# A change to a kernel

A Trainium2 kernel in raw Bass. Each change is traced through the code before it is run; then its result is given, and at the end why.

## The kernel

This version passes the check below. Parts that the changes do not touch are left out, as marked.

~~~python
from contextlib import ExitStack
import concourse.bass as bass
from concourse import mybir
F32 = mybir.dt.float32
F32R = mybir.dt.float32r
ALU = mybir.AluOpType
ACT = mybir.ActivationFunctionType
AX_X = mybir.AxisListType.X
P = 128
B, T, D = 4, 512, 320
L = 2
J, C = 1601, 192
H, DH = 20, 16
F = 4 * D
EPS = 1e-5
HG = 4
G = H // HG
TT = T // P
KC = 3
DC = [(c * P, min(P, D - c * P)) for c in range(KC)]
CC = C // 2
JP = J + 1
JT = (J + P - 1) // P
JN = [(n, min(512, JP - n)) for n in range(0, JP, 512)]
FM = F // P
RING = 3
DRING = 4
QK_RING = 3
class Attn:
    def __init__(self, keys, key_rows, units, unit_at, stage, slot0, kt0, num0):
        self.keys = keys
        self.kt = len(key_rows)
        self.key_rows = key_rows
        self.units = units
        self.unit_at = unit_at
        self.mt_at = self.kt - 1
        self.stage = stage
        self.slots = 4 * self.kt + 2
        self.slot0, self.kt0, self.num0 = slot0, kt0, num0
    def turn_slot(self, g):
        if isinstance(g, int):
            return self.slot0 + (0 if g == 0 else g * self.slots - 1)
        return g * self.slots + (self.slot0 - 1)
    def bank_at(self, g):
        return g * (4 + 2 * len(self.units)) + (POS[self.stage] + 2 * len(self.units))
def spread(n, kt, first, last):
    at = [0] * kt
    for i in range(n):
        at[first + i * (last - first + 1) // n] += 1
    return at
HALF = 802
SELF_UNITS = [(h, (q, q + 1), 0, T) for h in range(HG) for q in range(0, TT, 2)]
CROSS_UNITS = [(h, (q,), n, min(HALF, JP - n)) for h in range(HG) for q in range(TT) for n in (0, HALF)]
SELF = Attn(T, [P] * TT, SELF_UNITS, spread(len(SELF_UNITS), TT, 1, 3), "max1", 0, 0, 0)
CROSS = Attn(JP, [min(P, J - k * P) for k in range(JT)], CROSS_UNITS, spread(len(CROSS_UNITS), JT, 2, 11),
             "max2", G * SELF.slots, G * SELF.kt, G)
SLOTS = G * (SELF.slots + CROSS.slots)
KTS = G * (SELF.kt + CROSS.kt)
GROUPS = 2 * G
KT_CREDIT = 2 + TT
assert SELF.slots % RING == 0 and CROSS.slots % RING == 0 and SELF.kt0 % 2 == 0 and CROSS.kt0 % 2 == 0
STAGES = [("t1", KC, 1, 0), ("q1", KC, 1, 0), ("k1", KC, 1, 0), ("v1", TT, 1, 3),
# ... lines 63 to 66 left out
POS, COUNT, WIDTH, SKIP = {}, {}, {}, {}
BANKS = 0
for _name, _n, _w, _skip in STAGES:
    POS[_name], COUNT[_name], WIDTH[_name], SKIP[_name] = BANKS, _n, _w, _skip
    BANKS += _n * _w + _skip
assert BANKS % DRING == 0 and all(POS[s] % DRING == 0 for s in ("max1", "max2", "ff1"))
def done(stage, i=None):
    return POS[stage] + (COUNT[stage] if i is None else i + 1) * WIDTH[stage]
def begin(stage, i):
    return POS[stage] + (i + 1) * WIDTH[stage]
def step(stage, i):
    return WIDTH[stage] + (SKIP[stage] if i == COUNT[stage] - 1 else 0)
KEY_JOBS = [(c, n, cols) for n, cols in JN for c in range(KC)]
ROW_JOBS = [(c, 0, T) for c in range(KC)]
QK0 = {"q1": 0, "k1": KC, "q2": 2 * KC, "k2": 3 * KC}
QK_TILES = 3 * KC + len(KEY_JOBS)
assert QK_TILES % QK_RING == 0
STACK = {"q": (0, 1, 0), "k": (0, 0, 1)}
K_ROWS = 3 * DH
Q_ROWS = 64
STAGE_DMAS = 4
STORE_DMAS = 3
SMALL = ["q1", "k1", "v1", "q2"]
def blocks_kernel(nc, x, ctx_in, w, out):
    es = ExitStack()
    with es:
        def sb(name, shape, dt=F32):
            return es.enter_context(nc.sbuf_tensor(name, shape, dt))
        def sem(name):
            return es.enter_context(nc.semaphore(name))
# ... lines 97 to 101 left out
        brow = sb("brow", [P, 3, D])
        gcol = sb("gcol", [P, 3, 2, KC])
        b1col = sb("b1col", [P, 2, FM])
        X = sb("X", [P, TT, D])
        HN = sb("HN", [P, TT, D])
        hT = sb("hT", [P, KC, T])
        stats = sb("stats", [P, TT, 6])
        mv = sb("mv", [P, TT, 2])
        rstd = sb("rstd", [P, 2, TT])
        CT = sb("CT", [P, JT, C])
        cT_OA = sb("cT_OA", [P, 2 * JP])
        cT = cT_OA[0:CC, :].rearrange("p (c n) -> p c n", c=2)
        OA = cT_OA[:, 0:(G + 1) * T].rearrange("p (g n) -> p g n", g=G + 1)
        V_uT = sb("V_uT", [P, FM * T])
        V = V_uT[:, 0:JT * D].rearrange("p (k n) -> p k n", k=JT)
        uT = V_uT[:, :].rearrange("p (m n) -> p m n", m=FM)
        KS = sb("KS", [P, 2, 2, JP], F32R)
        QS = sb("QS", [P, 2, HG, T], F32R)
        VS = sb("VS", [P, 2, JT, HG, 32])
        ET = sb("ET", [P, 2, HG, T])
        QK = ET[:, :, :, :].rearrange("p a h n -> p (a h) n")
        OU = sb("OU", [P, T])
        RD = sb("RD", [P, TT, HG])
        mx = sb("mx", [P, TT, HG, 2])
        nm = sb("nm", [P, TT, HG])
        MS = sb("MS", [P, TT, 2, 2, 2])
        MT = sb("MT", [2 * HG, T])
# ... lines 129 to 131 left out
        pd = [es.enter_context(nc.psum_tensor(f"pd{i}", [P, 2, 512], F32)) for i in range(DRING // 2)]
        pr = [es.enter_context(nc.psum_tensor(f"pr{i}", [P, 512], F32)) for i in range(RING)]
        po = es.enter_context(nc.psum_tensor("po", [P, 512], F32))
        def bank(pos):
            return pd[(pos % DRING) // 2][:, pos % 2, :]
        def split_tile(q, part, rows, cols):
            return QK[0:rows, 2 * (q % QK_RING) + part, 0:cols]
        scr = {k: nc.dram_tensor("scr_" + k, (H, Q_ROWS if k[0] == "q" else K_ROWS, JP if k == "k2" else T), F32,
# ... lines 140 to 145 left out
        x_in = sem("x_in")
        ctx_loaded = sem("ctx_loaded")
        wff1_in = [sem(f"wff1_in{i}") for i in range(2)]
        bank_ready = sem("bank_ready")
        bank_free = sem("bank_free")
        slot_ready = sem("slot_ready")
        slot_free = sem("slot_free")
        high_ready = sem("high_ready")
        stored = [sem(f"stored{i}") for i in range(QK_RING)]
        stats_done = sem("stats_done")
# ... lines 156 to 159 left out
        bias_done = sem("bias_done")
        staged = sem("staged")
        vals_staged = sem("vals_staged")
        keys_done = sem("keys_done")
# ... lines 164 to 167 left out
        x_stored = sem("x_stored")
        passed = sem("passed")
        block = es.enter_context(nc.Block())
        def alone(eng):
            eng.sem_inc(passed, 1)
        def pairs(eng, group):
            with eng.Fori(0, G // 2) as i:
                group(i * 2, 0)
                group(i * 2 + 1, 1)
            group(G - 1, 0)
        W_LOADS = 4 * KC + 2 * HG + 2 + 3 + 6 * KC + 2
# ... lines 179 to 181 left out
        CONSTS = 6
        @block.sync
        def _(sp):
            sp.dma_start(out.rearrange("b (s p) d -> (b s) (p d)", p=32),
                         x.rearrange("b (s p) d -> (b s) (p d)", p=32)).then_inc(x_copied, 16)
            for s in stored:
                sp.sem_inc(s, 16 * STORE_DMAS)
            sp.sem_inc(max_in, 32)
            sp.wait_ge(x_copied, 16)
            sp.wait_ge(consts, CONSTS)
            ones = CT[0:2, :, :].rearrange("p t c -> p (t c)")[:, 0:JP]
            for par in range(2):
                for pair in range(2):
                    for e in (0, 64):
                        sp.dma_start(KS[e + 3 * DH:e + 3 * DH + 2, par, pair, :].bitcast(F32), ones
                                     ).then_inc(ones_in, 16)
            sp.wait_ge(zeroed, len(cleared))
            for k in ("q1", "q2"):
                for h in (0, H // 2):
                    sp.dma_start(scr[k][h:h + H // 2, K_ROWS:Q_ROWS, :].rearrange("h r n -> r h n"),
                                 V_uT[0:Q_ROWS - K_ROWS, :].rearrange("p (h n) -> p h n", h=H // 2)
                                 ).then_inc(ones_in, 16)
            sp.wait_ge(ones_in, 16 * 12)
            with sp.Fori(0, L) as l:
                def load(dst, src):
                    sp.dma_start(dst, src).then_inc(w_in, 16)
                def layer(name):
                    a = w[name]
                    return a[bass.ds(l, 1)].rearrange(
                        "l " + " ".join("abc"[:len(a.shape) - 1]) + " -> (l a) " + " ".join("bc"[:len(a.shape) - 2]))
# ... lines 212 to 229 left out
                with sp.Fori(0, B) as b:
                    it = l * B + b
                    entry = out[bass.ds(b, 1)].rearrange("b (t p) d -> p (b t) d", p=P)
                    sp.dma_start(X[:, :, :], entry).then_inc(x_in, 16)
                    full = (JT - 1) * P
                    sp.dma_start(CT[:, 0:JT - 1, :], ctx_in[bass.ds(b, 1), 0:full, :].rearrange(
                        "b (t p) c -> p (b t) c", p=P)).then_inc(ctx_loaded, 16)
                    sp.dma_start(CT[0:J - full, JT - 1, :], ctx_in[bass.ds(b, 1), full:J, :].rearrange(
                        "b p c -> (b p) c")).then_inc(ctx_loaded, 16)
                    def store(kind, jobs):
                        for i, (c, n0, cols) in enumerate(jobs):
                            q, (r, m) = QK0[kind] + i, DC[c]
                            sp.wait_ge(bank_free, it * BANKS + DRING + done(kind, i))
                            for k, part in enumerate(STACK[kind[0]]):
                                sp.dma_start(scr[kind][r // DH:(r + m) // DH, k * DH:(k + 1) * DH, n0:n0 + cols],
                                             split_tile(q, part, m, cols)).then_inc(stored[q % QK_RING], 16)
                    def wait_stored(tiles):
                        for s in range(QK_RING):
                            n = (tiles - s + QK_RING - 1) // QK_RING
                            sp.wait_ge(stored[s], it * (16 * STORE_DMAS * QK_TILES // QK_RING) + 16 * STORE_DMAS * (1 + n))
                            alone(sp)
                    def attention(a, qs, ks):
                        def group(g, par):
                            sp.wait_ge(keys_done, it * KTS + g * a.kt + (KT_CREDIT + a.kt0 - a.kt))
                            for e in range(2):
                                sp.dma_start(KS[64 * e:64 * e + K_ROWS, par, :, 0:a.keys].bitcast(F32),
                                             ks[bass.ds(g * HG + e, HG // 2, 2), :, :].rearrange("h r n -> r h n")
                                             ).then_inc(staged, 16)
                                sp.dma_start(QS[64 * e:64 * e + Q_ROWS, par, e::2, :].bitcast(F32),
                                             qs[bass.ds(g * HG + e, HG // 2, 2), :, :].rearrange("h r n -> r h n")
                                             ).then_inc(staged, 16)
                            sp.wait_ge(slot_free, it * SLOTS + RING + 1 + a.turn_slot(g))
                            for e in range(2):
                                r = 64 * e + K_ROWS
                                sp.dma_start(QS[r:r + 2, par, e::2, :].bitcast(F32), MT[4 * e:4 * e + 4, :]
                                             ).then_inc(max_in, 16)
                        group(0, 0)
                        with sp.Fori(0, G // 2) as i:
                            group(i * 2 + 1, 1)
                            group(i * 2 + 2, 0)
# ... lines 270 to 273 left out
                    store("q2", ROW_JOBS)
                    store("k2", KEY_JOBS)
                    wait_stored(QK_TILES)
                    attention(CROSS, scr["q2"], scr["k2"])
                    with sp.Fori(0, FM // 2) as i:
                        for a in range(2):
                            m = i * 2 + a
                            sp.wait_ge(bank_ready, it * BANKS + m * 2 + (POS["ff1"] - 2))
                            for v in range(2):
                                for c, (r, rows) in enumerate(DC):
                                    sp.dma_start(wff1[0:rows, a, c, v, :],
                                                 w["ff_w1"][bass.ds(l, 1), r:r + rows, bass.ds(m * P + v * F, P)
                                                            ].rearrange("l p n -> (l p) n")).then_inc(wff1_in[a], 16)
                    sp.wait_ge(bank_free, it * BANKS + DRING + BANKS)
                    sp.dma_start(entry, X[:, :, :]).then_inc(x_stored, 16)
                    sp.wait_ge(x_stored, it * 16 + 16)
                    alone(sp)
        @block.gpsimd
        def _(pool):
            gp = nc.gpsimd
            for t in cleared:
                gp.memset(t, 0.0).then_inc(zeroed, 1)
            pool.sem_inc(vals_staged, 1)
            gp.memset(minus_half[:, :], -0.5).then_inc(consts, 1)
            gp.memset(OU[:, :], 1.0).then_inc(consts, 1)
            gp.memset(CT[:, :, :], 1.0).then_inc(consts, 1)
            pool.wait_ge(zeroed, len(cleared))
            gp.affine_select(out=ident[:, :], in_=ident[:, :], compare_op=ALU.not_equal, fill=1.0,
                             base=0, pattern=[[-1, P]], channel_multiplier=1).then_inc(consts, 1)
            of_head = sel[:, :].rearrange("p (a m) -> p a m", a=HG)
            gp.affine_select(out=of_head, in_=of_head, compare_op=ALU.not_equal, fill=1.0,
                             base=-DH, pattern=[[-32, HG], [0, 32]], channel_multiplier=1).then_inc(consts, 1)
            gp.memset(VS[:, :, :, :, DH:DH + 1], 1.0).then_inc(consts, 1)
            with pool.Fori(0, L) as l:
                pool.wait_ge(w_in, l * (16 * W_LOADS) + 16 * W_LOADS)
                alone(pool)
                with pool.Fori(0, B) as b:
                    it = l * B + b
                    def norm_scale(i):
                        pool.wait_ge(mean_done, it * (3 * TT) + TT * (i + 1))
                        alone(pool)
                        gp.tensor_scalar(rstd[:, 0, :], mv[:, :, 1], EPS, None, ALU.add).then_inc(var_done, 1)
                        pool.wait_ge(var_done, it * 3 + i + 1)
                        gp.tensor_tensor(rstd[:, 1, :], rstd[:, 0, :], minus_half[:, :], ALU.pow
                                         ).then_inc(rstd_done, 1)
                        pool.wait_ge(norm_done, it * (3 * TT) + TT * (i + 1))
                        for t in range(TT):
                            gp.tensor_tensor(X[:, t, :], X[:, t, :], brow[:, i, :], ALU.add).then_inc(bias_done, 1)
                    def attention(a, stage):
                        def stage_values(g, par):
                            pool.wait_ge(keys_done, it * KTS + g * a.kt + (KT_CREDIT + a.kt0 - a.kt))
                            alone(pool)
                            for k in range(0, a.kt, 4):
                                n = min(4, a.kt - k)
                                ins = gp.tensor_copy(VS[:, par, k:k + n, :, 0:DH],
                                                     V[:, k:k + n, bass.ds(g * (HG * DH), HG * DH)].rearrange(
                                                         "p k (h d) -> p k h d", h=HG))
                            ins.then_inc(vals_staged, 1)
                        pool.wait_ge(bank_free, it * BANKS + DRING + done(stage))
                        alone(pool)
                        pairs(pool, stage_values)
                    norm_scale(0)
                    attention(SELF, "v1")
                    norm_scale(1)
                    attention(CROSS, "v2")
                    norm_scale(2)
        @block.scalar
        def _(act):
            act.sem_inc(slot_free, RING)
            act.sem_inc(sums_out, 1)
            with act.Fori(0, L) as l:
                act.wait_ge(w_in, l * (16 * W_LOADS) + 16 * W_LOADS)
                with act.Fori(0, B) as b:
                    it = l * B + b
                    def high(kind, jobs, scale):
                        for i, (c, n0, cols) in enumerate(jobs):
                            q, m = QK0[kind] + i, DC[c][1]
                            act.wait_ge(bank_ready, it * BANKS + done(kind, i))
                            act.wait_ge(stored[q % QK_RING], it * (16 * STORE_DMAS * QK_TILES // QK_RING) + 16 * STORE_DMAS * (1 + q // QK_RING))
                            nc.scalar.activation(split_tile(q, 0, m, cols).bitcast(F32R),
                                                 bank(POS[kind] + i)[0:m, 0:cols], ACT.Copy, scale=scale
                                                 ).then_inc(high_ready, 1)
                    def attention(a):
                        def turn(g, r, slot, skip=0):
                            act.wait_ge(max_in, it * (32 * GROUPS) + g * 32 + 32 * (a.num0 + 1))
                            act.wait_ge(slot_ready, it * SLOTS + slot + 1)
                            nc.scalar.copy(MT[:, :], pr[r % RING][0:2 * HG, :]).then_inc(slot_free, 1 + skip)
                        def group(g, par, last=False):
                            r, slot = 1, g * a.slots + (a.slot0 + 1)
                            for k, m in enumerate(a.key_rows):
                                act.wait_ge(keys_done, it * KTS + g * a.kt + (a.kt0 + k + KT_CREDIT - 1))
                                for h in range(HG):
                                    act.wait_ge(slot_ready, it * SLOTS + slot + 1)
                                    skip = last and k == a.kt - 1 and h == HG - 1
                                    nc.scalar.activation(ET[0:m, (par * a.kt + k) % 2, h, :], pr[r % RING][0:m, :],
                                                         ACT.Exp).then_inc(slot_free, 2 if skip else 1)
                                    r, slot = r + 1, slot + 1
                                if k == a.mt_at and not last:
                                    turn(g + 1, r, slot, skip=1)
                            act.wait_ge(keys_done, it * KTS + g * a.kt + (a.kt0 + a.kt + KT_CREDIT))
                            act.wait_ge(bank_free, it * BANKS + (a.bank_at(g) + 4 + DRING))
                            nc.scalar.copy(OU[:, :], po[:, :]).then_inc(sums_out, 1)
                        turn(0, 0, a.slot0)
                        with act.Fori(0, G // 2) as i:
                            group(i * 2, 0)
                            group(i * 2 + 1, 1)
                        group(G - 1, 0, last=True)
                    high("q1", ROW_JOBS, DH ** -0.5)
                    high("k1", ROW_JOBS, 1.0)
                    attention(SELF)
                    high("q2", ROW_JOBS, DH ** -0.5)
                    high("k2", KEY_JOBS, 1.0)
                    attention(CROSS)
                    with act.Fori(0, FM // 2) as i:
                        for j in range(2):
                            m = i * 2 + j
                            act.wait_ge(bank_ready, it * BANKS + m * 2 + (POS["ff1"] + 1))
                            act.wait_ge(bank_free, it * BANKS + m * 2 + (POS["ff1"] + DRING - 2))
                            nc.scalar.activation(ET[:, 0, j, :], bank(2 * j), ACT.Gelu,
                                                 bias=b1col[:, 1, bass.ds(m, 1)]).then_inc(gate_done, 1)
        @block.vector
        def _(dve):
            v = nc.vector
            dve.sem_inc(bank_free, DRING)
            with dve.Fori(0, L) as l:
                dve.wait_ge(w_in, l * (16 * W_LOADS) + 16 * W_LOADS)
                alone(dve)
                with dve.Fori(0, B) as b:
                    it = l * B + b
                    def normalise(i):
                        for t in range(TT):
                            v.bn_stats(stats[:, t, :], X[:, t, :]).then_inc(stats_done, 1)
                        for t in range(TT):
                            dve.wait_ge(stats_done, it * (3 * TT) + TT * i + t + 1)
                            alone(dve)
                            v.bn_aggr(mv[:, t, :], stats[:, t, :]).then_inc(mean_done, 1)
                        dve.wait_ge(rstd_done, it * 3 + i + 1)
                        for t in range(TT):
                            v.tensor_scalar(HN[:, t, :], X[:, t, :], mv[:, t, 0:1], rstd[:, 1, t:t + 1],
                                            ALU.subtract, ALU.mult).then_inc(norm_done, 1)
                        stage = f"t{i + 1}"
                        for c, (r, m) in enumerate(DC):
                            dve.wait_ge(bank_ready, it * BANKS + done(stage, c))
                            v.tensor_scalar(hT[0:m, c, :], bank(POS[stage] + c)[0:m, :], gcol[0:m, i, 0, c:c + 1],
                                            gcol[0:m, i, 1, c:c + 1], ALU.mult, ALU.add
                                            ).then_inc(bank_free, step(stage, c))
                    def low(kind, jobs, scale):
                        for i, (c, n0, cols) in enumerate(jobs):
                            q, m = QK0[kind] + i, DC[c][1]
                            dve.wait_ge(high_ready, it * QK_TILES + q + 1)
                            v.scalar_tensor_tensor(split_tile(q, 1, m, cols), bank(POS[kind] + i)[0:m, 0:cols],
                                                   scale, split_tile(q, 0, m, cols), ALU.mult, ALU.subtract
                                                   ).then_inc(bank_free, step(kind, i))
                    def take_values(stage, rows, groups):
                        dve.wait_ge(vals_staged, it * GROUPS + groups + 1)
                        for k, m in enumerate(rows):
                            dve.wait_ge(bank_ready, it * BANKS + done(stage, k))
                            v.tensor_copy(V[0:m, k, :], bank(POS[stage] + k)[0:m, 0:D]
                                          ).then_inc(bank_free, step(stage, k))
                    def attention(a):
                        def maxima(g, at):
                            for u, (h, qts, n0, cols) in enumerate(a.units):
                                dve.wait_ge(bank_ready, it * BANKS + at + (2 * u + 2))
                                both = pd[u % 2]
                                if a is SELF:
                                    v.reduce_max(mx[:, qts[0]:qts[0] + 2, h, 0], both[:, :, 0:cols], AX_X
                                                 ).then_inc(bank_free, 2)
                                else:
                                    v.reduce_max(mx[:, qts[0], h, n0 // HALF:n0 // HALF + 1],
                                                 both[:, :, :].rearrange("p a n -> p (a n)")[:, 0:cols], AX_X
                                                 ).then_inc(bank_free, 2)
                            dve.wait_ge(bank_free, it * BANKS + at + (2 * len(a.units) + DRING))
                            by_parity = nm[:, :, :].rearrange("p t (b e) -> p t e b", e=2)
                            v.tensor_reduce(nm[:, :, :], mx[:, :, :, 0:1 if a is SELF else 2], AX_X, ALU.max,
                                            negate=True).then_inc(max_steps, 1)
                            dve.wait_ge(max_steps, it * (3 * GROUPS) + g * 3 + (3 * a.num0 + 1))
                            v.tensor_copy(MS[:, :, :, 0, :].bitcast(F32R), by_parity).then_inc(max_steps, 1)
                            dve.wait_ge(max_steps, it * (3 * GROUPS) + g * 3 + (3 * a.num0 + 2))
                            v.tensor_tensor(MS[:, :, :, 1, :], by_parity, MS[:, :, :, 0, :], ALU.subtract
                                            ).then_inc(max_steps, 1)
                        def divide(g, at):
                            dve.wait_ge(bank_ready, it * BANKS + at + 2)
                            v.reciprocal(RD[:, :, :].rearrange("p t h -> p (t h)"), pd[0][:, 0, 0:TT * HG]
                                         ).then_inc(bank_free, 2)
                            dve.wait_ge(bank_ready, it * BANKS + at + 4)
                            dst = OA[:, G, :] if g is G else OA[:, bass.ds(g, 1), :].rearrange("p g n -> p (g n)")
                            v.tensor_tensor(dst, pd[1][:, 0, :], OU[:, :], ALU.mult).then_inc(bank_free, 2)
                        maxima(0, POS[a.stage])
                        with dve.Fori(0, G - 1) as i:
                            divide(i, a.bank_at(i))
                            maxima(i + 1, a.bank_at(i) + 4)
                        divide(G - 1, a.bank_at(G - 1))
                        divide(G, a.bank_at(G - 1) + 4)
                    def add_to_x(stage, biases):
                        for t in range(TT):
                            dve.wait_ge(bias_done, it * (3 * TT) + TT * biases + t + 1)
                            dve.wait_ge(bank_ready, it * BANKS + done(stage, t))
                            v.tensor_tensor(X[:, t, :], bank(POS[stage] + t)[:, 0:D], X[:, t, :], ALU.add
                                            ).then_inc(bank_free, step(stage, t))
                        dve.wait_ge(bank_free, it * BANKS + DRING + done(stage))
                        alone(dve)
# ... lines 475 to 483 left out
                    for c in range(2):
                        for i, (n0, cols) in enumerate(JN):
                            j = c * len(JN) + i
                            dve.wait_ge(bank_ready, it * BANKS + done("tc", j))
                            if n0 + cols > J:
                                v.tensor_copy(cT[:, c, J:JP], bank(POS["tc"] + j)[0:CC, J - 1 - n0:J - n0])
# ... lines 490 to 497 left out
                    with dve.Fori(0, FM // 2) as i:
                        for j in range(2):
# ... lines 500 to 502 left out
                            v.scalar_tensor_tensor(uT[:, bass.ds(m, 1), :].rearrange("p m n -> p (m n)"),
                                                   bank(2 * j + 1), b1col[:, 0, bass.ds(m, 1)], ET[:, 0, j, :],
                                                   ALU.add, ALU.mult).then_inc(bank_free, 2)
                    add_to_x("ff2", 2)
        @block.tensor
        def _(pe):
            mm = nc.tensor.matmul
            pe.sem_inc(keys_done, KT_CREDIT)
            pe.wait_ge(zeroed, len(cleared))
            pe.wait_ge(consts, CONSTS)
            pe.wait_ge(ones_in, 16 * 12)
            with pe.Fori(0, L) as l:
                pe.wait_ge(w_in, l * (16 * W_LOADS) + 16 * W_LOADS)
                alone(pe)
                with pe.Fori(0, B) as b:
                    it = l * B + b
                    def turn_norm(i):
                        stage = f"t{i + 1}"
                        for c, (r, m) in enumerate(DC):
                            pe.wait_ge(bank_free, it * BANKS + begin(stage, c))
                            alone(pe)
                            for t in range(TT):
                                if c == 0:
                                    pe.wait_ge(norm_done, it * (3 * TT) + TT * i + t + 1)
                                ins = nc.tensor.transpose(bank(POS[stage] + c)[0:m, t * P:(t + 1) * P],
                                                          HN[:, t, r:r + m], ident[:, :])
                            ins.then_inc(bank_ready, step(stage, c))
                    def project(kind):
                        for c, (r, m) in enumerate(DC):
                            pe.wait_ge(bank_free, it * BANKS + begin(kind, c))
                            for k in range(KC):
                                ins = mm(bank(POS[kind] + c)[0:m, :], wsq[kind][:, k, r:r + m], hT[:, k, :],
                                         start=k == 0, stop=k == KC - 1)
                            ins.then_inc(bank_ready, step(kind, c))
                    def attention(a):
                        def unit(par, u, at):
                            h, qts, n0, cols = a.units[u]
                            pe.wait_ge(bank_free, it * BANKS + at + (2 * u + 2))
                            if a is SELF:
                                parts = [(q, j, 0, cols) for j, q in enumerate(qts)]
                            else:
                                parts = [(qts[0], 0, n0, 512), (qts[0], 1, n0 + 512, cols - 512)]
                            for q, j, n, width in parts:
                                ins = mm(pd[u % 2][:, j, 0:width], QS[:, par, h, q * P:(q + 1) * P],
                                         KS[:, par, h // 2, n:n + width], start=True, stop=True)
                            ins.then_inc(bank_ready, 2)
                        def turn_max(g, r, slot, skip=0):
                            pe.wait_ge(slot_free, it * SLOTS + slot + 1)
                            pe.wait_ge(max_steps, it * (3 * GROUPS) + g * 3 + 3 * (a.num0 + 1))
                            for q in range(TT):
                                ins = mm(pr[r % RING][0:2 * HG, q * P:(q + 1) * P],
                                         MS[:, q, :, :, :].rearrange("p e a b -> p (e a b)"), ident[:, :],
                                         start=True, stop=True)
                            ins.then_inc(slot_ready, 1 + skip)
                        def weigh(g, par, k):
                            m = a.key_rows[k]
                            for h in range(HG):
                                n = 4 * (k + 1)
                                if h == 0:
                                    pe.wait_ge(slot_free, it * SLOTS + g * a.slots + (a.slot0 + 1 + n + RING))
                                ins = mm(po[32 * h:32 * h + 32, :], VS[0:m, par, k, h, :],
                                         ET[0:m, (par * a.kt + k) % 2, h, :], start=k == 0, stop=k == a.kt - 1)
                            ins.then_inc(keys_done, 1)
                        def turn_divisors(g, at):
                            pe.wait_ge(sums_out, it * GROUPS + g + (a.num0 + 1))
                            pe.wait_ge(bank_free, it * BANKS + at + 2)
                            for q in range(TT):
                                ins = mm(pd[0][:, 0, q * HG:(q + 1) * HG], OU[:, q * P:(q + 1) * P], sel[:, ::32],
                                         start=True, stop=True)
                            ins.then_inc(bank_ready, 2)
                        def spread_reciprocals(at):
                            pe.wait_ge(bank_free, it * BANKS + at + (DRING + 2))
                            for q in range(TT):
                                for h in range(HG):
                                    ins = mm(pd[1][32 * h:32 * h + 32, 0, q * P:(q + 1) * P],
                                             RD[:, q, h:h + 1].to_broadcast([P, 32]), ident[:, :],
                                             start=True, stop=True)
                            ins.then_inc(bank_ready, 2)
                        def group(g, par, last=False):
                            r, slot, u = 1, g * a.slots + (a.slot0 + 1), 0
                            at = a.bank_at(g)
                            if not last:
                                nxt = g + 1
                            pe.wait_ge(max_in, it * (32 * GROUPS) + g * 32 + 32 * (a.num0 + 2))
                            for k, m in enumerate(a.key_rows):
                                for h in range(HG):
                                    pe.wait_ge(slot_free, it * SLOTS + slot + 1)
                                    skip = last and k == a.kt - 1 and h == HG - 1
                                    mm(pr[r % RING][0:m, :], KS[:, par, h // 2, k * P:k * P + m], QS[:, par, h, :],
                                       start=True, stop=True).then_inc(slot_ready, 2 if skip else 1)
                                    r, slot = r + 1, slot + 1
                                    if k == 0 and h == 2:
                                        turn_divisors(g, at)
                                if k == 1:
                                    spread_reciprocals(at)
                                if not last:
                                    if u == 0 and a.unit_at[k]:
                                        pe.wait_ge(staged, it * (16 * STAGE_DMAS * GROUPS) + nxt * (16 * STAGE_DMAS)
                                                   + 16 * STAGE_DMAS * (a.num0 + 1))
                                    for _ in range(a.unit_at[k]):
                                        unit(1 - par, u, at + 4)
                                        u += 1
                                if k == 1:
                                    pe.wait_ge(vals_staged, it * GROUPS + g + (a.num0 + 2))
                                if k:
                                    weigh(g, par, k - 1)
                                if k == a.mt_at and not last:
                                    turn_max(nxt, r, slot, skip=1)
                            weigh(g, par, a.kt - 1)
                            if last:
                                turn_divisors(G, at + 4)
                                spread_reciprocals(at + 4)
                        pe.wait_ge(staged, it * (16 * STAGE_DMAS * GROUPS) + 16 * STAGE_DMAS * (a.num0 + 1))
                        for u in range(len(a.units)):
                            unit(0, u, POS[a.stage])
# ... lines 618 to 622 left out
                    def project_out(kind):
                        pe.wait_ge(bank_free, it * BANKS + (DRING + POS[kind]))
                        for t in range(TT):
                            pe.wait_ge(bank_free, it * BANKS + begin(kind, t))
                            for g in range(G):
                                ins = mm(bank(POS[kind] + t)[:, 0:D], OA[:, g + 1, t * P:(t + 1) * P], wo[kind][:, g, :],
                                         start=g == 0, stop=g == G - 1)
                            ins.then_inc(bank_ready, step(kind, t))
                    turn_norm(0)
                    pe.wait_ge(bank_free, it * BANKS + (DRING + done("t1")))
                    project("q1")
                    project("k1")
                    for t in range(TT):
                        pe.wait_ge(bank_free, it * BANKS + begin("v1", t))
                        for k in range(KC):
                            ins = mm(bank(POS["v1"] + t)[:, 0:D], hT[:, k, t * P:(t + 1) * P], wsq["v1"][:, k, :],
                                     start=k == 0, stop=k == KC - 1)
                        ins.then_inc(bank_ready, step("v1", t))
                    attention(SELF)
                    project_out("o1")
# ... lines 643 to 691 left out
_W = ["n1_g", "n1_b", "q1", "k1", "v1", "o1_w", "o1_b", "n2_g", "n2_b", "q2", "k2", "v2", "o2_w", "o2_b",
      "n3_g", "n3_b", "ff_w1", "ff_b1", "ff_w2", "ff_b2"]
def kernel(**inputs):
# ... lines 695 to 703 left out
    aps = {name: nc.dram_tensor(name, a.shape, mybir.dt.from_np(a.dtype), kind="ExternalInput").ap()
           for name, a in arrays.items()}
    out = nc.dram_tensor("out_dram", (B, T, D), F32, kind="ExternalOutput").ap()
# ... lines 707 to 709 left out
~~~

## The check

Each version is built for the chip and then run in the instruction-level simulator with its race detector on. The run must end, and the outputs must be finite and agree with the reference within bounds. A version can fail by a data race, a semaphore race, a deadlock, NaN or inf, wrong values, a read of memory that it has not written, or a refusal by the build. The simulator fills memory that was never written with NaN and refuses most reads of bytes that still belong to an earlier tile.

## Change 1, to the kernel above

~~~diff
--- before.py
+++ after.py
@@ -27,20 +27,20 @@
 DRING = 4
 QK_RING = 3
 class Attn:
-    def __init__(self, keys, key_rows, units, unit_at, stage, slot0, kt0, num0):
+    def __init__(self, keys, key_rows, units, unit_at, mt_at, stage, slot0, kt0, num0):
         self.keys = keys
         self.kt = len(key_rows)
         self.key_rows = key_rows
         self.units = units
         self.unit_at = unit_at
-        self.mt_at = self.kt - 1
+        self.mt_at = mt_at
         self.stage = stage
         self.slots = 4 * self.kt + 2
         self.slot0, self.kt0, self.num0 = slot0, kt0, num0
     def turn_slot(self, g):
-        if isinstance(g, int):
-            return self.slot0 + (0 if g == 0 else g * self.slots - 1)
-        return g * self.slots + (self.slot0 - 1)
+        if isinstance(g, int) and g == 0:
+            return self.slot0
+        return g * self.slots + (self.slot0 + 1 - self.slots + 4 * (self.mt_at + 1))
     def bank_at(self, g):
         return g * (4 + 2 * len(self.units)) + (POS[self.stage] + 2 * len(self.units))
 def spread(n, kt, first, last):
@@ -51,8 +51,8 @@
 HALF = 802
 SELF_UNITS = [(h, (q, q + 1), 0, T) for h in range(HG) for q in range(0, TT, 2)]
 CROSS_UNITS = [(h, (q,), n, min(HALF, JP - n)) for h in range(HG) for q in range(TT) for n in (0, HALF)]
-SELF = Attn(T, [P] * TT, SELF_UNITS, spread(len(SELF_UNITS), TT, 1, 3), "max1", 0, 0, 0)
-CROSS = Attn(JP, [min(P, J - k * P) for k in range(JT)], CROSS_UNITS, spread(len(CROSS_UNITS), JT, 2, 11),
+SELF = Attn(T, [P] * TT, SELF_UNITS, spread(len(SELF_UNITS), TT, 0, 2), 2, "max1", 0, 0, 0)
+CROSS = Attn(JP, [min(P, J - k * P) for k in range(JT)], CROSS_UNITS, spread(len(CROSS_UNITS), JT, 1, 10), 11,
              "max2", G * SELF.slots, G * SELF.kt, G)
 SLOTS = G * (SELF.slots + CROSS.slots)
 KTS = G * (SELF.kt + CROSS.kt)
@@ -70,6 +70,7 @@
     POS[_name], COUNT[_name], WIDTH[_name], SKIP[_name] = BANKS, _n, _w, _skip
     BANKS += _n * _w + _skip
 assert BANKS % DRING == 0 and all(POS[s] % DRING == 0 for s in ("max1", "max2", "ff1"))
+UNIT_PLACES = {0: (), 1: (3,), 2: (1, 4), 3: (0, 2, 4), 4: (0, 1, 3, 4)}
 def done(stage, i=None):
     return POS[stage] + (COUNT[stage] if i is None else i + 1) * WIDTH[stage]
 def begin(stage, i):
@@ -103,6 +104,7 @@
         gcol = sb("gcol", [P, 3, 2, KC])
         b1col = sb("b1col", [P, 2, FM])
         X = sb("X", [P, TT, D])
+        XN = sb("XN", [P, TT, D])
         HN = sb("HN", [P, TT, D])
         hT = sb("hT", [P, KC, T])
         stats = sb("stats", [P, TT, 6])
@@ -187,6 +189,7 @@
             for s in stored:
                 sp.sem_inc(s, 16 * STORE_DMAS)
             sp.sem_inc(max_in, 32)
+            sp.sem_inc(x_stored, 16)
             sp.wait_ge(x_copied, 16)
             sp.wait_ge(consts, CONSTS)
             ones = CT[0:2, :, :].rearrange("p t c -> p (t c)")[:, 0:JP]
@@ -202,6 +205,15 @@
                                  V_uT[0:Q_ROWS - K_ROWS, :].rearrange("p (h n) -> p h n", h=H // 2)
                                  ).then_inc(ones_in, 16)
             sp.wait_ge(ones_in, 16 * 12)
+            def load_entry(b):
+                full = (JT - 1) * P
+                sp.dma_start(XN[:, :, :], out[bass.ds(b, 1)].rearrange("b (t p) d -> p (b t) d", p=P)
+                             ).then_inc(x_in, 16)
+                sp.dma_start(CT[:, 0:JT - 1, :], ctx_in[bass.ds(b, 1), 0:full, :].rearrange(
+                    "b (t p) c -> p (b t) c", p=P)).then_inc(ctx_loaded, 16)
+                sp.dma_start(CT[0:J - full, JT - 1, :], ctx_in[bass.ds(b, 1), full:J, :].rearrange(
+                    "b p c -> (b p) c")).then_inc(ctx_loaded, 16)
+            load_entry(0)
             with sp.Fori(0, L) as l:
                 def load(dst, src):
                     sp.dma_start(dst, src).then_inc(w_in, 16)
@@ -230,12 +242,6 @@
                 with sp.Fori(0, B) as b:
                     it = l * B + b
                     entry = out[bass.ds(b, 1)].rearrange("b (t p) d -> p (b t) d", p=P)
-                    sp.dma_start(X[:, :, :], entry).then_inc(x_in, 16)
-                    full = (JT - 1) * P
-                    sp.dma_start(CT[:, 0:JT - 1, :], ctx_in[bass.ds(b, 1), 0:full, :].rearrange(
-                        "b (t p) c -> p (b t) c", p=P)).then_inc(ctx_loaded, 16)
-                    sp.dma_start(CT[0:J - full, JT - 1, :], ctx_in[bass.ds(b, 1), full:J, :].rearrange(
-                        "b p c -> (b p) c")).then_inc(ctx_loaded, 16)
                     def store(kind, jobs):
                         for i, (c, n0, cols) in enumerate(jobs):
                             q, (r, m) = QK0[kind] + i, DC[c]
@@ -250,7 +256,8 @@
                             alone(sp)
                     def attention(a, qs, ks):
                         def group(g, par):
-                            sp.wait_ge(keys_done, it * KTS + g * a.kt + (KT_CREDIT + a.kt0 - a.kt))
+                            if not (isinstance(g, int) and g == 0):
+                                sp.wait_ge(slot_ready, it * SLOTS + g * a.slots + (a.slot0 - a.slots + 1))
                             for e in range(2):
                                 sp.dma_start(KS[64 * e:64 * e + K_ROWS, par, :, 0:a.keys].bitcast(F32),
                                              ks[bass.ds(g * HG + e, HG // 2, 2), :, :].rearrange("h r n -> r h n")
@@ -274,6 +281,10 @@
                     store("q2", ROW_JOBS)
                     store("k2", KEY_JOBS)
                     wait_stored(QK_TILES)
+                    sp.wait_ge(bias_done, it * (3 * TT) + TT)
+                    sp.wait_ge(bank_free, it * BANKS + DRING + done("tc"))
+                    alone(sp)
+                    load_entry((b + 1) % B)
                     attention(CROSS, scr["q2"], scr["k2"])
                     with sp.Fori(0, FM // 2) as i:
                         for a in range(2):
@@ -286,7 +297,7 @@
                                                             ].rearrange("l p n -> (l p) n")).then_inc(wff1_in[a], 16)
                     sp.wait_ge(bank_free, it * BANKS + DRING + BANKS)
                     sp.dma_start(entry, X[:, :, :]).then_inc(x_stored, 16)
-                    sp.wait_ge(x_stored, it * 16 + 16)
+                    sp.wait_ge(x_stored, it * 16 + 32)
                     alone(sp)
         @block.gpsimd
         def _(pool):
@@ -317,8 +328,11 @@
                         gp.tensor_tensor(rstd[:, 1, :], rstd[:, 0, :], minus_half[:, :], ALU.pow
                                          ).then_inc(rstd_done, 1)
                         pool.wait_ge(norm_done, it * (3 * TT) + TT * (i + 1))
+                        if i == 0:
+                            pool.wait_ge(x_stored, it * 16 + 16)
                         for t in range(TT):
-                            gp.tensor_tensor(X[:, t, :], X[:, t, :], brow[:, i, :], ALU.add).then_inc(bias_done, 1)
+                            gp.tensor_tensor(X[:, t, :], (X if i else XN)[:, t, :], brow[:, i, :], ALU.add
+                                             ).then_inc(bias_done, 1)
                     def attention(a, stage):
                         def stage_values(g, par):
                             pool.wait_ge(keys_done, it * KTS + g * a.kt + (KT_CREDIT + a.kt0 - a.kt))
@@ -354,22 +368,23 @@
                                                  bank(POS[kind] + i)[0:m, 0:cols], ACT.Copy, scale=scale
                                                  ).then_inc(high_ready, 1)
                     def attention(a):
-                        def turn(g, r, slot, skip=0):
+                        def turn(g, r, slot):
                             act.wait_ge(max_in, it * (32 * GROUPS) + g * 32 + 32 * (a.num0 + 1))
-                            act.wait_ge(slot_ready, it * SLOTS + slot + 1)
-                            nc.scalar.copy(MT[:, :], pr[r % RING][0:2 * HG, :]).then_inc(slot_free, 1 + skip)
+                            act.wait_ge(slot_ready, it * SLOTS + slot + 2)
+                            nc.scalar.copy(MT[:, :], pr[r % RING][0:2 * HG, :]).then_inc(slot_free, 1)
                         def group(g, par, last=False):
                             r, slot = 1, g * a.slots + (a.slot0 + 1)
                             for k, m in enumerate(a.key_rows):
                                 act.wait_ge(keys_done, it * KTS + g * a.kt + (a.kt0 + k + KT_CREDIT - 1))
                                 for h in range(HG):
-                                    act.wait_ge(slot_ready, it * SLOTS + slot + 1)
-                                    skip = last and k == a.kt - 1 and h == HG - 1
+                                    act.wait_ge(slot_ready, it * SLOTS + slot + 2)
+                                    skip = k == a.kt - 1 and h == HG - 1
                                     nc.scalar.activation(ET[0:m, (par * a.kt + k) % 2, h, :], pr[r % RING][0:m, :],
                                                          ACT.Exp).then_inc(slot_free, 2 if skip else 1)
                                     r, slot = r + 1, slot + 1
                                 if k == a.mt_at and not last:
-                                    turn(g + 1, r, slot, skip=1)
+                                    turn(g + 1, r, slot)
+                                    r, slot = r + 1, slot + 1
                             act.wait_ge(keys_done, it * KTS + g * a.kt + (a.kt0 + a.kt + KT_CREDIT))
                             act.wait_ge(bank_free, it * BANKS + (a.bank_at(g) + 4 + DRING))
                             nc.scalar.copy(OU[:, :], po[:, :]).then_inc(sums_out, 1)
@@ -401,15 +416,16 @@
                 with dve.Fori(0, B) as b:
                     it = l * B + b
                     def normalise(i):
+                        src = X if i else XN
                         for t in range(TT):
-                            v.bn_stats(stats[:, t, :], X[:, t, :]).then_inc(stats_done, 1)
+                            v.bn_stats(stats[:, t, :], src[:, t, :]).then_inc(stats_done, 1)
                         for t in range(TT):
                             dve.wait_ge(stats_done, it * (3 * TT) + TT * i + t + 1)
                             alone(dve)
                             v.bn_aggr(mv[:, t, :], stats[:, t, :]).then_inc(mean_done, 1)
                         dve.wait_ge(rstd_done, it * 3 + i + 1)
                         for t in range(TT):
-                            v.tensor_scalar(HN[:, t, :], X[:, t, :], mv[:, t, 0:1], rstd[:, 1, t:t + 1],
+                            v.tensor_scalar(HN[:, t, :], src[:, t, :], mv[:, t, 0:1], rstd[:, 1, t:t + 1],
                                             ALU.subtract, ALU.mult).then_inc(norm_done, 1)
                         stage = f"t{i + 1}"
                         for c, (r, m) in enumerate(DC):
@@ -508,6 +524,7 @@
         def _(pe):
             mm = nc.tensor.matmul
             pe.sem_inc(keys_done, KT_CREDIT)
+            pe.sem_inc(slot_ready, 1)
             pe.wait_ge(zeroed, len(cleared))
             pe.wait_ge(consts, CONSTS)
             pe.wait_ge(ones_in, 16 * 12)
@@ -546,18 +563,18 @@
                                 ins = mm(pd[u % 2][:, j, 0:width], QS[:, par, h, q * P:(q + 1) * P],
                                          KS[:, par, h // 2, n:n + width], start=True, stop=True)
                             ins.then_inc(bank_ready, 2)
-                        def turn_max(g, r, slot, skip=0):
+                        def turn_max(g, r, slot):
                             pe.wait_ge(slot_free, it * SLOTS + slot + 1)
                             pe.wait_ge(max_steps, it * (3 * GROUPS) + g * 3 + 3 * (a.num0 + 1))
                             for q in range(TT):
                                 ins = mm(pr[r % RING][0:2 * HG, q * P:(q + 1) * P],
                                          MS[:, q, :, :, :].rearrange("p e a b -> p (e a b)"), ident[:, :],
                                          start=True, stop=True)
-                            ins.then_inc(slot_ready, 1 + skip)
-                        def weigh(g, par, k):
+                            ins.then_inc(slot_ready, 1)
+                        def weigh(g, par, k, last):
                             m = a.key_rows[k]
                             for h in range(HG):
-                                n = 4 * (k + 1)
+                                n = 4 * (k + 1) + (1 if k > a.mt_at and not last else 0)
                                 if h == 0:
                                     pe.wait_ge(slot_free, it * SLOTS + g * a.slots + (a.slot0 + 1 + n + RING))
                                 ins = mm(po[32 * h:32 * h + 32, :], VS[0:m, par, k, h, :],
@@ -581,34 +598,37 @@
                         def group(g, par, last=False):
                             r, slot, u = 1, g * a.slots + (a.slot0 + 1), 0
                             at = a.bank_at(g)
-                            if not last:
-                                nxt = g + 1
+                            nxt = g + 1
+                            def next_unit(k, place, u):
+                                if last or place not in UNIT_PLACES[a.unit_at[k]]:
+                                    return u
+                                if u == 0:
+                                    pe.wait_ge(staged, it * (16 * STAGE_DMAS * GROUPS) + nxt * (16 * STAGE_DMAS)
+                                               + 16 * STAGE_DMAS * (a.num0 + 1))
+                                unit(1 - par, u, at + 4)
+                                return u + 1
                             pe.wait_ge(max_in, it * (32 * GROUPS) + g * 32 + 32 * (a.num0 + 2))
                             for k, m in enumerate(a.key_rows):
                                 for h in range(HG):
                                     pe.wait_ge(slot_free, it * SLOTS + slot + 1)
-                                    skip = last and k == a.kt - 1 and h == HG - 1
+                                    skip = k == a.kt - 1 and h == HG - 1
                                     mm(pr[r % RING][0:m, :], KS[:, par, h // 2, k * P:k * P + m], QS[:, par, h, :],
                                        start=True, stop=True).then_inc(slot_ready, 2 if skip else 1)
                                     r, slot = r + 1, slot + 1
                                     if k == 0 and h == 2:
                                         turn_divisors(g, at)
-                                if k == 1:
-                                    spread_reciprocals(at)
-                                if not last:
-                                    if u == 0 and a.unit_at[k]:
-                                        pe.wait_ge(staged, it * (16 * STAGE_DMAS * GROUPS) + nxt * (16 * STAGE_DMAS)
-                                                   + 16 * STAGE_DMAS * (a.num0 + 1))
-                                    for _ in range(a.unit_at[k]):
-                                        unit(1 - par, u, at + 4)
-                                        u += 1
+                                    if k == 0 and h == 3:
+                                        spread_reciprocals(at)
+                                    u = next_unit(k, h, u)
                                 if k == 1:
                                     pe.wait_ge(vals_staged, it * GROUPS + g + (a.num0 + 2))
                                 if k:
-                                    weigh(g, par, k - 1)
+                                    weigh(g, par, k - 1, last)
+                                u = next_unit(k, 4, u)
                                 if k == a.mt_at and not last:
-                                    turn_max(nxt, r, slot, skip=1)
-                            weigh(g, par, a.kt - 1)
+                                    turn_max(nxt, r, slot)
+                                    r, slot = r + 1, slot + 1
+                            weigh(g, par, a.kt - 1, last)
                             if last:
                                 turn_divisors(G, at + 4)
                                 spread_reciprocals(at + 4)
~~~

### Trace

1. The diff, in order:
 - `Attn` takes `mt_at`. `turn_slot` is re-derived. SELF units spread over k 0..2 with `mt_at` 2, and CROSS over 1..10 with 11.
 - `UNIT_PLACES` maps a unit count to places in a key tile.
 - New SBUF tensor `XN` [128, 4, 320]. `x_stored` gets 16 at the start.
 - SP: `load_entry` fills `XN` and `CT` early. KS/QS staging waits on `slot_ready` instead of `keys_done`. The `x_stored` wait moves up by 16.
 - Pool: bias add reads `XN` for i = 0, behind `x_stored`.
 - ACT: slot waits become `slot + 2`, the turn is one slot, and the skip moves to the last Exp.
 - DVE: the first norm reads `XN`.
 - PE: `slot_ready` gets 1. `weigh` shifts by one after the turn. Units at places 0 to 3 and `spread_reciprocals` move inside the `h` loop.

2. Slot arithmetic. SELF has kt = 4 and slots = 18. Group 0 uses slots 1..12 for k = 0..2, slot 13 for the turn, and 14..17 for k = 3. The last score adds 2, covering number 18. Group 1 starts at slot 19 with r = 1. `turn_slot(1)` = 18 + 0 + 1 - 18 + 12 = 13, in agreement. The whole of SELF adds 1 + 4·18 + 17 = 90 = G·slots, so CROSS starts at 90. The numbering closes.

3. Can a PSUM slot be overwritten early? Slot 19 uses bank 1 and waits for `slot_free` 20. That value is 3 + 17, reached when slot 16, the previous user of bank 1, is freed. Slot 20 uses bank 2 and waits for 21; after slot 17's double increment the count is 22. For `weigh` with k = 3, n = 17 and the wait is 1 + 17 + 3 = 21, beyond the 20 that slot 16 leaves, so all four Exps are done. Closed.

4. Does the new SP wait protect KS and QS? For SELF g = 2 it asks for 36 + 0 - 18 + 1 = 19. Slot 16 leaves 18, and slot 17, the last score of group 0, takes it to 20. TensorE matmuls complete in program order by the Trainium skill's TensorE page, so every reader of parity 0 has finished. CROSS g = 1 asks for 91 = 1 + 90, all of SELF. Group 0 has no wait, but its scratch load follows `wait_stored`, whose q tiles come from projections issued after the previous attention on PE. That closes too.

5. `XN`, its writers and readers. `load_entry(0)` follows the `x_copied` and `ones_in` waits, so `out` is filled and `CT` is no longer the source of ones. The later load waits for `bias_done` it·12 + 4. Pool issued those adds after `norm_done`, so DVE and Pool are both finished with `XN`. At b = 3 it loads row 0, stored in an earlier iteration whose `x_stored` wait passed. The DVE wait on `x_in` is in a left-out part. Growth is 5120 bytes; the printed large tensors come to about 145 KB with it, and the weights inferred from their use to about 53 KB, below the 208 KiB usable. No overflow shows.

6. `x_stored`: 16 at the start, and each store is waited to it·16 + 32 before the next. Only one DMA is in flight on it, so no mixed count meets Pool's it·16 + 16.

7. Where the SELF units land. `spread(8, 4, 0, 2)` places unit i at i·3 // 8: 0,0,0,1,1,1,2,2. So `unit_at` = [3, 3, 2, 0], and `UNIT_PLACES[3]` = (0, 2, 4). For CROSS, `spread(32, 13, 1, 10)` gives counts of 3 or 4 in k = 1..10 and 0 at k = 0. All the counts are keys in the table.

8. PE order in SELF group 0, k = 0:
 - h = 0: the score matmul, then `u = next_unit(k, h, u)`. Place 0 is in (0, 2, 4) and `last` is false, so `unit(1 - par, 0, at + 4)` is issued.
 - h = 2: score, `turn_divisors(g, at)`, then unit 1.
 - h = 3: score, `spread_reciprocals(at)`; then place 4, unit 2.
 Thus unit 0 now stands before both divisor steps. In the old code the units started at k = 1, after `spread_reciprocals`.

9. Can unit 0 pass its wait? It executes `pe.wait_ge(bank_free, it * BANKS + at + (2 * u + 2))` with the passed position `at + 4` and u = 0. With A = `bank_at(0)` = POS["max1"] + 16, it needs A + 6. `bank_free` begins at DRING = 4 and counts every consumed position. Once all eight units of group 0 are reduced it is A + 4. The missing 2 belong to positions A and A + 1, the divisor bank `pd[0]`.

10. Who supplies those 2? DVE, after `maxima(0, POS[a.stage])`, enters `divide(i, a.bank_at(i))`, which first waits for `bank_ready` ≥ A + 2. After the eight initial units `bank_ready` is A. The next PE increment in program order would come from unit 0 itself, which is waiting, or from `turn_divisors`, queued behind it at h = 2. The DVE reciprocal that adds 2 to `bank_free` therefore cannot start.

11. Could another engine add to `bank_free`? ACT, Pool and SP only wait on it; DVE's increments sit in its in-order program. `maxima(1, ...)` follows `divide(0)`. The `staged` wait in front of unit 0 can pass, since SP's group 1 staging needs `slot_ready` ≥ 1 at it = 0, behind group 0's wait for `slot_free` ≥ 4, which ACT's turn copy meets, so it offers no way out. The calling lines of `group` are left out (618 to 622), but the first group is non-last under any call that leaves the others work, and whether `next_unit` issues a unit at a place does not depend on g here.

12. CROSS would escape this, because its first unit comes at k = 1. It is never reached: SELF group 0 of layer 0, batch 0 comes first.

13. Weighing. Slots, staging and the `XN` prefetch hold on the printed lines. The build acceptance of `(b + 1) % B` on a loop value is unknown and minor. The cycle of steps 9 and 10 is independent of timing: PE waits for `bank_free` A + 6, DVE for `bank_ready` A + 2, each owed by the other. The forecast is a deadlock in the first self-attention group.

Verdict before the run: it deadlocks (chance of passing: 3 in 100).

### Result

The version deadlocked.

~~~text
DeadlockException: Deadlock detected!
simulate(): machine quiescent with 10 timeline(s) still parked — deadlock:
  Core 0: DVE waits for PE, PE waits for DVE.
  The program has branches, so an instruction said to be still to come may never run.
  Core 0: DVE is stuck at I-3004 (EventSemaphore, just before kernel.py:472): bank_ready (Sem109) is 32 and must be >= 34. PE I-3839 (Matmult, kernel.py:544) adds 1 on each pass of its loop, and PE is stuck in that loop at I-4020; 206 more instructions would add to it.
  Core 0: PE is stuck at I-4020 (Matmult, kernel.py:563): bank_free (Sem110) is 36 and must be >= 38. DVE I-2889 (TensorScalarPtr, kernel.py:433) adds 1 on each pass of its loop, and DVE is stuck in that loop at I-3004; 160 more instructions would add to it.
  Core 0: ACT is stuck at I-1028 (Activation, kernel.py:382): slot_ready (Sem111) is 3 and must be >= 4. PE I-3975 (Matmult, kernel.py:570) adds 1 on each pass of its loop, and PE is stuck in that loop at I-4020; 209 more instructions would add to it.
  Core 0: SP is stuck at I-288 (DMACopy, kernel.py:271): slot_free (Sem112) is 5 and must be >= 17. ACT I-994 (TensorCopy, kernel.py:374) adds 1 on each pass of its loop, and ACT is stuck in that loop at I-1028; 209 more instructions would add to it.
  Core 0: PL is
~~~

## Trying a fix

Steps 8 to 10: with A = 32, PE's `bank_free` 36 against 38 is unit 0's wait, and DVE's `bank_ready` 32 against 34 is `divide`'s. SELF units must start after `spread_reciprocals`, so at k = 1 as in CROSS, and still end before `turn_max` at k = 2.

~~~diff
--- before.py
+++ after.py
@@ -52,5 +52,5 @@
 SELF_UNITS = [(h, (q, q + 1), 0, T) for h in range(HG) for q in range(0, TT, 2)]
 CROSS_UNITS = [(h, (q,), n, min(HALF, JP - n)) for h in range(HG) for q in range(TT) for n in (0, HALF)]
-SELF = Attn(T, [P] * TT, SELF_UNITS, spread(len(SELF_UNITS), TT, 0, 2), 2, "max1", 0, 0, 0)
+SELF = Attn(T, [P] * TT, SELF_UNITS, spread(len(SELF_UNITS), TT, 1, 2), 2, "max1", 0, 0, 0)
 CROSS = Attn(JP, [min(P, J - k * P) for k in range(JT)], CROSS_UNITS, spread(len(CROSS_UNITS), JT, 1, 10), 11,
              "max2", G * SELF.slots, G * SELF.kt, G)
~~~

`spread` now gives [0, 4, 4, 0], and `UNIT_PLACES[4]` places all eight units after both divisor steps, so DVE's reciprocal can raise `bank_free` to 38. No unit falls behind `turn_max`, and the slot numbers and the space do not move. The risk left is a second fault, hidden so far, in the early `XN` and `CT` loads or in CROSS, whose `ctx_loaded` and `x_in` waits are in left-out lines. The printed counts close, which weighs for a pass. Chance of passing: 86 in 100.

The patched version failed with a semaphore race.

~~~text
SemaphoreRace: The program ends on core 0 but no engine of the core is ordered after these semaphore increments. Wait for each on core 0 before the program ends (a plain Pool drain also waits for Pool's own DMAs):
  semaphore $106 ctx_loaded: SP (I-457) (incremented it to 288)
~~~

### A second try, on top of the first

The first fault is gone: the run reached its end, and a fault that the deadlock hid now shows. `load_entry` runs once before the loops and once in each of the L·B = 8 passes, nine times in all. Each call adds 2·16 to `ctx_loaded`, which gives the 288 of the message. The passes use one load each, so the ninth, issued by `load_entry((b + 1) % B)` in the last pass, has no user, and its increments from 256 to 288 are never waited for. For `x_in` too, nine loads give 144, while eight passes likely wait only to 128 in the left-out lines, though the message names only `ctx_loaded`. This repair waits for both full counts before the program ends. SP issued the loads, and behind its loops the wait delays no other engine's work.

~~~diff
--- before.py
+++ after.py
@@ -300,4 +300,7 @@
                     sp.wait_ge(x_stored, it * 16 + 32)
                     alone(sp)
+            sp.wait_ge(x_in, 16 * (L * B + 1))
+            sp.wait_ge(ctx_loaded, 32 * (L * B + 1))
+            alone(sp)
         @block.gpsimd
         def _(pool):
~~~

The waits ask for 144 and 288, exactly what nine calls add, so they end and order SP after every increment of the two semaphores. In SP's section nothing follows them but one `sem_inc` of `passed`, as after some of the other SP waits, and no engine depends on it, so no cycle can form. The message came at the program's end, so most checks have already run. The comparison of the outputs is the main risk left. Chance of passing: 91 in 100.

The patched version passed the check.

The run confirms that the two patches together pass; the patched version was not run on a chip. They cure both faults. Given up are SELF units in key tile 0, so `spread` fills k = 1 and 2 only; CROSS keeps its earlier start. That gives up more than the fault asks for. The first try's "so at k = 1" is too strict: at k = 0 the places 3 and 4 also come after `spread_reciprocals`, so a single unit there, with `UNIT_PLACES[1]` = (3,), would keep the order. The ninth load still runs and is now waited for. The message names only `ctx_loaded`. The `x_in` wait rests on a guess at left-out lines, and neither it nor the last `alone(sp)` was tested alone.

## Why change 1 failed

The rule of the deadlock comes from the code: positions are counted in order across `turn_divisors`, `spread_reciprocals` and the next group's units, so the divisor matmuls must precede those units on PE. The kernel before the change kept units out of k = 0. A chip would hang too, since both waits are real semaphore waits in in-order programs.

The rule of the second fault comes from the check: some engine of the core must be ordered after a DMA's increments before the program ends. Before the change each load was issued in the pass that used it, so the last pass left none over. A prefetch for the next pass leaves one.

The trace in hindsight. The forecast of the deadlock was right. Steps 8 to 10 decided it: the unit's place before `turn_divisors`, then the two waits at A + 6 and A + 2.

Step 5 rested on a left-out `x_in` wait and inferred weight sizes, and step 11 on the left-out callers of `group`. The result settles that the build accepts `(b + 1) % B` and bears out that group 0 runs as non-last. The message also bears out step 11 on staging: PE is past the `staged` wait, and SP is already at its `slot_free` wait for 17, which matches the `turn_slot(1)` = 13 of step 2.

The trace named no second fault, and the run after the first try showed one. Step 5 followed the load of row 0 at b = 3 to its source, but did not ask who waits for it in the last pass of the last layer. Step 13's claim that the `XN` prefetch holds was therefore too strong: the `load_entry` that carries it leaves a last load with no wait, which the message shows for its `CT` half.

To carry over. When matmuls are moved earlier on an in-order engine and share cumulative position counters with other work, list the new issue order of the first trip and check that each wait's count is supplied by work not queued behind it. When a load is moved one pass ahead, check the last trip too: its load has no user, and unless it is left out, some engine must still be ordered after its increments before the program ends.
